# A change to a kernel

A Trainium2 kernel in raw Bass. Each change is traced through the code before it is run; then its result is given, and at the end why.

## The inputs

From the reference program:

~~~python
kernel_name = 'mk_hybrid_d1_jaxref_r8_2d2a67'
~~~

The reference program's inputs, by name, type and shape:

~~~text
L0_attn_a_q: float32 [16, 512, 128]
L0_attn_a_Wq: float32 [128, 128]
L0_attn_a_Wk: float32 [128, 128]
L0_attn_a_Wv: float32 [128, 128]
L0_attn_a_Wo: float32 [128, 128]
L0_attn_a_gamma: float32 [16]
L0_attn_b_norm_weight: float32 [128]
L0_attn_b_Lambda_re: float32 [32]
L0_attn_b_Lambda_im: float32 [32]
L0_attn_b_log_step: float32 [32]
L0_attn_b_B_re: float32 [32, 128]
L0_attn_b_B_im: float32 [32, 128]
L0_attn_b_C_re: float32 [128, 32]
L0_attn_b_C_im: float32 [128, 32]
L0_attn_b_D: float32 [128]
L0_ffn_ln_w: float32 [128]
L0_ffn_ln_b: float32 [128]
L0_ffn_Wqkv: float32 [1536, 128]
L0_ffn_Wout_l: float32 [128, 512]
L0_ffn_rt_q: float32 [1, 128]
L0_ffn_rt_kv: float32 [1, 128]
L0_ffn_gamma: float32 [128]
L0_ffn_Wq: float32 [512, 128]
L0_ffn_Wkv: float32 [1024, 128]
L0_ffn_Wout_h: float32 [128, 512]
L0_ffn_null_kv: float32 [2, 8, 64]
L0_ffn_null_q: float32 [128]
~~~

## The kernel

This version passes the check below. Parts that the changes do not touch are left out, as marked.

~~~python
from contextlib import ExitStack
import numpy as np
import concourse.bass as bass
from concourse import mybir
F32 = mybir.dt.float32
BF16 = mybir.dt.bfloat16
ALU = mybir.AluOpType
ACT = mybir.ActivationFunctionType
AX = mybir.AxisListType.X
P = 128
B, S, E = 16, 512, 128
NT = S // P
T = B * NT
BANK = 512
RH, RD = 16, 8
HEADS = [(u % 4) * 4 + u // 4 for u in range(RH)]
RCOLS = sum(P * (t + 1) for t in range(NT))
RDIAG = [P * t for t in range(NT)]
RREST = [0, 2 * BANK - P, 2 * BANK, BANK]
H, DH, W = 8, 64, 64
HP = H // 2
NQ, NKV = 64, 128
ITERS = 50
FETCH = 9.0 / 8.0
UNITS = 2 * NT
HU = H // 2
# ... lines 27 to 59 left out
def wait(e, sem, v):
    if isinstance(v, int) and v <= 0:
        return
    e.wait_ge(sem, v)
def apart(e):
    e.nop(nofuse=True)
def in_pairs(e, step):
    for i in range(B // 2):
        step(i)
# ... lines 69 to 85 left out
        self.e, self.sem, self.n = e, sem, 0
# ... lines 87 to 90 left out
def stage_rbf(nc, K, A):
    with ExitStack() as ctx:
        sb = lambda n, s, d=F32: ctx.enter_context(nc.sbuf_tensor("r_" + n, s, d))
        ps = lambda n, s, d=F32: ctx.enter_context(nc.psum_tensor("r_" + n, s, d))
        sem = Semaphores(nc, ctx, "r_")
# ... lines 96 to 110 left out
        ot = sb("ot", [P, S])
# ... lines 112 to 119 left out
        s_w = sem("w")
# ... lines 121 to 144 left out
        s_ot = sem("ot")
        s_wo = sem("wo")
        s_xa = sem("xa")
        s_bn = sem("bn")
        USES = 5
# ... lines 150 to 155 left out
        NORMS = 6 * RD
# ... lines 157 to 164 left out
        heads = HEADS
# ... lines 166 to 173 left out
        def _(sp):
            x_d = A["x"].rearrange("(t p) d -> p t d", p=P)
            for q in range(len(XQ) - 1):
                t = slice(XQ[q], XQ[q + 1])
                if q == 1:
                    sp.wait_ge(s_w, 16 * len(K["first"]))
                sp.dma_start(K["x"][:, t, :], x_d[:, t, :]).then_inc(s_x[q], 16)
            sp.wait_ge(s_one, 1)
            for o in range(2):
                for e in range(2):
                    at = NORMS + 3 * (1 - o)
                    sp.dma_start(rows_d[o, at:at + 3, e], ones[:]).then_inc(s_on, 16)
            sp.wait_ge(s_on, 16 * 4)
# ... lines 187 to 191 left out
            def batch(b, par):
                for o in range(2):
                    sp.wait_ge(s_p3, 3 * b + o + 1)
# ... lines 195 to 200 left out
                sp.wait_ge(s_p3, 3 * b + 3)
                for o in range(2):
                    for half in range(2):
                        at = NORMS + 3 * o
# ... lines 205 to 207 left out
                sp.wait_ge(s_wm, MAIN * (b + 1))
                sp.wait_ge(s_wn, SIDE * (b + 1))
                wait(sp, s_dg, PAIRS * (b - 1))
                wait(sp, s_of, PAIRS * (b - 1))
                if b == 0:
# ... lines 213 to 219 left out
                    for c in range(HH // 2):
                        sp.wait_ge(s_early[c], 16 * 4)
# ... lines 222 to 227 left out
                sp.wait_ge(s_ld[par], loaded(b))
            for b in range(B):
                batch(b, b % 2)
                if b == 1:
                    for dst, src in K["later"]:
                        sp.dma_start(dst, src).then_inc(s_late, 16)
            sp.wait_ge(s_late, 16 * len(K["later"]))
        @block.tensor
        def _(pe):
            def use(b, k):
                wait(pe, s_me, USES * b + k)
# ... lines 239 to 281 left out
            def values(b, par, q, piece):
                if piece == 0:
                    pe.wait_ge(s_mv, PAIRS * b + 2 * q + 2)
                    if q == 0:
                        pe.wait_ge(s_me, USES * (b + 1))
                        wait(pe, s_ot, b)
                for t, on in PIECES[piece]:
                    at, n, q0 = (RDIAG[t], P, P * t) if on else (RREST[t], P * t, 0)
# ... lines 290 to 302 left out
            def output(b, done):
                pe.wait_ge(s_ot, b + 1)
                pe.wait_ge(s_me, done)
                wait(pe, s_xa, b)
                for j in range(NT):
                    mm = nc.tensor.matmul(misc[:, j * P:(j + 1) * P], ot[:, j * P:(j + 1) * P], K["wo"][:],
                                          start=True, stop=True)
                mm.then_inc(s_wo, 1)
            pe.wait_ge(s_w, 16 * len(K["first"]))
# ... lines 312 to 331 left out
        def _(act):
            for dst, src in K["first"]:
                act.dma_start(dst, src).then_inc(s_w, 16)
# ... lines 335 to 339 left out
            def squares(b, o):
                act.wait_ge(s_mp, USES * b + 2 + o)
                nc.scalar.activation(sq[:, o, :], misc[:], ACT.Square).then_inc(s_sq, 1)
            def first_part(b, k):
                if k == 3:
                    act.wait_ge(s_mp, USES * b + k + 1)
# ... lines 346 to 351 left out
                nc.scalar.activation(dst, src, ACT.Copy, scale=(None, -2.0, 1.0, 1.0)[k]).then_inc(s_p1, 1)
            def leave_values(b):
                act.wait_ge(s_pv, 4 * (b + 1))
                wait(act, s_wo, b)
                nc.scalar.activation(ot[:], acc[:], ACT.Copy).then_inc(s_ot, 1)
            def leave(b, k):
# ... lines 358 to 362 left out
                act.wait_ge(s_mp, USES * b + k + 1)
                if k == 0:
                    nc.scalar.activation(zt[:], misc[:], ACT.Copy).then_inc(s_me, 1)
                else:
# ... lines 367 to 369 left out
                    nc.scalar.activation(vp[:, b % 2].rearrange("p j g (q c) -> p j g q c", q=4)[:, :, :, :, 0:RD],
                                         misc[:].rearrange("p (j g q d) -> p j g q d", j=NT, g=4, q=4),
                                         ACT.Copy).then_inc(s_me, 1)
            def exps(n, e, cols, ready, done):
                h = heads[2 * (n % PAIRS) + e]
                act.wait_ge(ready, n + 1)
                nc.scalar.activation(pr[:, n % RING, e, cols], dist[:, e, cols], ACT.Exp,
                                     scale=K["negc"][:, h:h + 1]).then_inc(done, 1)
# ... lines 378 to 397 left out
        def _(dve):
# ... lines 399 to 406 left out
            def scaled(tiles, k):
                link(nc.vector.tensor_scalar(rstd[:, tiles], K["mv"][:, tiles, 1], 1e-5, None, ALU.add))
                dve.wait_ge(s_sd, k)
                link(nc.vector.reciprocal(rstd[:, tiles], rstd[:, tiles]))
            def norm(b):
                wait(dve, s_mp, USES * (b - 1) + 1)
# ... lines 413 to 417 left out
            def second_rest(b, k):
                if k in (0, 4):
                    return
                src, first, left = ((misc[:], part[:, k - 1, 0, :], rest[:, k - 1, :]) if k < 3 else
# ... lines 422 to 426 left out
                dve.wait_ge(s_me, USES * b + k + 1)
# ... lines 428 to 430 left out
            def residual(b):
# ... lines 432 to 463 left out
            dve.wait_ge(s_w, 16 * len(K["first"]))
# ... lines 465 to 505 left out
def stage_scores(nc, K, tag):
    with ExitStack() as ctx:
        sb = lambda n, s, d=F32: ctx.enter_context(nc.sbuf_tensor(tag + "s_" + n, s, d))
        ps = lambda n, s, d=F32: ctx.enter_context(nc.psum_tensor(tag + "s_" + n, s, d))
        sem = Semaphores(nc, ctx, tag + "s_")
# ... lines 511 to 513 left out
        tp = ps("tp", [P, 2, BANK])
# ... lines 515 to 558 left out
        def _(act):
            act.wait_ge(s_d, 1)
            nc.scalar.activation(K["rstd"][:], K["rstd"][:], ACT.Sqrt).then_inc(s_a, 1)
            for b in range(B):
                act.wait_ge(s_t, b + 1)
                wait(act, s_s, b - 1)
                nc.scalar.activation(yt[:, b % 2, :], tp[:, b % 2, :], ACT.Copy).then_inc(s_te, 1)
# ... lines 566 to 569 left out
            nc.scalar.activation(K["srow"][:], rows[0:2 * B, :], ACT.Copy).then_inc(s_re, 1)
# ... lines 571 to 581 left out
        def _(pe):
            def turn(b):
                pe.wait_ge(s_y, b + 1)
                wait(pe, s_te, b - 1)
                for j in range(NT):
                    mm = nc.tensor.transpose(tp[:, b % 2, j * P:(j + 1) * P], K["y"][:, b * NT + j, :], K["ident"][:])
                mm.then_inc(s_t, 1)
# ... lines 589 to 592 left out
            turn(0)
            turn(1)
            pe.wait_ge(s_z, 2)
            for b in range(B):
                score(b)
                if b + 2 < B:
                    turn(b + 2)
        work.close()
        sem.end()
def stage_light(nc, K, tag, C=None):
    with ExitStack() as ctx:
        sb = lambda n, s, d=F32: ctx.enter_context(nc.sbuf_tensor(tag + "l_" + n, s, d))
        ps = lambda n, s, d=F32: ctx.enter_context(nc.psum_tensor(tag + "l_" + n, s, d))
        sem = Semaphores(nc, ctx, tag + "l_")
        PW = P + W
        z = sb("z", [P, NT, P])
        xt = sb("xt", [P, S])
        qt = sb("qt", [P, 2, HP, S])
        kt = sb("kt", [P, 2, HP, S])
        vv = sb("vv", [P, 2, NT, 2, 2, 2, DH])
        vs = sb("vs", [P, 2, NT, 2, 2, DH])
        nb = sb("nb", [P, 2, HU])
        sums = sb("sums", [P, 2, HU])
        rs = sb("rs", [P, 2, HU])
        p = sb("p", [P, 2, HU, PW])
        pn = sb("pn", [P, 2, HU * PW])
        pt = sb("pt", [P, 2, HU * PW])
        late = sb("late", [P, 2, 2 * P])
        ot = sb("ot", [P, 2, HP, P])
        ones = sb("ones", [P, W])
        none = sb("none", [P, 2 * W])
        sm = ps("sm", [P, 2, 2, BANK])
        tp = ps("tp", [P, BANK])
        xa = ps("xa", [P, 2, BANK])
        pj = ps("pj", [P, BANK])
        XS, XO = 2 * P, 2 * P
        SCALE = float(DH) ** -0.5
        s_i = sem("i")
# ... lines 631 to 637 stand in the diff
        s_rs = sem("rs")
# ... lines 639 to 644 stand in the diff
        s_w = sem("w")
        s_la = sem("la")
        s_sc = sem("sc")
        s_sk = sem("sk")
        s_sl = sem("sl")
        USES = 1 + 2 * HP + NT
        SEARCH = B - 4
        R2 = 2 * B
        LASTK = 2 * (NKV // 8) + 6
# ... lines 654 to 658 left out
        s_ta = sem("ta")
        s_to = sem("to")
        s_tt = sem("tt")
        s_pd = sem("pd")
        s_cn = sem("cn")
# ... lines 664 to 723 stand in the diff
                            r = slice(64 * e, 64 * e + 64)
                            nc.tensor.matmul(sm[64 * half:64 * half + 64, u % 2, e, 0:2 * PW]
                                             .rearrange("p (h k) -> p h k", h=2)[:, :, P:],
                                             ones[r, :], none[r, :].rearrange("p (h k) -> p h k", h=2),
                                             start=True, stop=True)
                for cc in range(2):
                    c = 2 * g + cc
                    for side in range(2):
                        for e in range(2):
                            r = slice(64 * e, 64 * e + 64)
                            for w in range(2):
                                at = i * P + W * w
                                if side and not (i > 0 if w == 0 else i < NT - 1):
                                    continue
                                k0, kn = (at + W * (2 * w - 1), W) if side else (i * P, P)
                                mm = nc.tensor.matmul(
# ... lines 740 to 766 stand in the diff
                        for e in range(2):
                            k = 2 * e + cc
                            nc.tensor.matmul(xa[64 * e:64 * e + 64, r, cc * P:(cc + 1) * P], vv[rows, par, i, cc, g, e, :],
                                             pt[rows, u % 2, k * P:(k + 1) * P], start=cc == 0, stop=False,
                                             skip_group_check=True)
                for half, j in ((0, i - 1), (1, i + 1)):
                    if not 0 <= j < NT:
                        continue
                    for cc in range(2):
                        rows = slice(64 * cc, 64 * cc + 64)
                        for e in range(2):
                            v = vs[rows, par, j, g, e, :] if cc == half else vv[rows, par, j, cc, g, e, :]
                            at = HU * P + e * P + half * W
                            mm = nc.tensor.matmul(xa[64 * e:64 * e + 64, cc, cc * P + half * W:cc * P + half * W + W], v,
# ... lines 781 to 810 stand in the diff
                for j in range(NT):
# ... lines 812 to 844 stand in the diff
                for k in heads:
                    ins = nc.scalar.activation(p[:, u % 2, k, :], sm[:, u % 2, k // 2, k % 2 * PW:(k % 2 + 1) * PW],
                                               ACT.Exp, bias=nb[:, u % 2, k:k + 1], accum_out=sums[:, u % 2, k:k + 1])
                if heads[-1] == HU - 1:
                    ins.then_inc(s_ex, 1)
            def waves(b):
                if b == ANGLES - 1:
                    nc.scalar.activation(C["dt"][:], K["log_step"][:], ACT.Exp).then_inc(s_ca, 1)
                if b == ANGLES + 1:
                    act.wait_ge(s_cn, 1)
                    nc.scalar.activation(C["mag"][:], C["t"][:], ACT.Exp).then_inc(s_ca, 1)
                if b == FRACTIONS - 1:
                    act.wait_ge(s_cn, SINES)
                    nc.scalar.activation(C["sin"][:], C["th"][:], ACT.Sin).then_inc(s_ca, 1)
                    nc.scalar.activation(C["cos"][:], C["n"][:], ACT.Sin).then_inc(s_ca, 1)
                    nc.scalar.preload_act_table_set("natural_log_exp_and_others")
            def route(k):
                act.wait_ge(s_sk, k + 1)
                nc.scalar.activation(K["shift"][:], K["shift"][:], ACT.Exp, accum_out=K["sum"][:]).then_inc(s_sl, 1)
# ... lines 864 to 918 stand in the diff
                g = u % 2
                nc.vector.tensor_tensor(ot[:, u // 2 % 2, 2 * g:2 * g + 2, :],
                                        xa[:, 0, 0:2 * P].rearrange("p (c q) -> p c q", q=P),
                                        late[:, u % 2, :].rearrange("p (c q) -> p c q", q=P), ALU.add).then_inc(s_oe, 1)
            def residual(t):
                dve.wait_ge(s_w, t + 1)
                nc.vector.tensor_tensor(K["x"][:, t, :], K["x"][:, t, :], xa[:, 1, XO:XO + P], ALU.add).then_inc(s_la, 1)
            def route_shift(k):
                wait(dve, s_sc, 2 * k)
                nc.vector.tensor_tensor(K["m"][:], K["smax"][:], K["na"][:], ALU.min).then_inc(s_sc, 1)
                dve.wait_ge(s_sc, 2 * k + 1)
                nc.vector.tensor_scalar(K["shift"][:], K["srow"][:], K["na"][:, 0:1], K["m"][:, 0:1],
                                        ALU.min, ALU.subtract).then_inc(s_sk, 1)
            def route_step(k):
                dve.wait_ge(s_sl, 2 * k + 2)
                nc.vector.scalar_tensor_tensor(K["na"][:], K["lns"][:], K["m"][:, 0:1],
                                               K["router_rows"][0:2 * B, 0:1], ALU.add, ALU.add).then_inc(s_sc, 1)
            def pick(k):
                R = K["router_rows"]
                half = 1 + NQ // 4
                wait(dve, s_tk, k)
                if k == 0:
                    dve.wait_ge(s_sc, 8 * SEARCH)
                    ins = nc.vector.tensor_scalar(picks[:], K["srow"][:], K["na"][:, 0:1], 0.0, ALU.subtract, ALU.min)
                elif k == half:
                    ins = nc.vector.tensor_scalar(some[:], picks[:], 0.0, None, ALU.is_lt)
                elif k == LASTK - 4:
                    ins = nc.vector.tensor_scalar(picks[:], picks[:], 0.0, None, ALU.is_lt)
                elif k == LASTK - 3:
                    ins = nc.vector.scalar_tensor_tensor(picks[:], some[:], R[0:R2, 3:4], picks[:], ALU.max, ALU.min)
                elif k == LASTK - 2:
                    dve.wait_ge(s_to, 1)
                    ins = nc.vector.tensor_tensor_scan(some[:], one[:], picks[:], 0.0, ALU.mult, ALU.add)
                elif k == LASTK - 1:
                    ins = nc.vector.scalar_tensor_tensor(some[:], some[:], R[0:R2, 2:3], picks[:], ALU.subtract, ALU.mult)
                elif k == LASTK:
                    ins = nc.vector.tensor_scalar(some[:], some[:], R[0:R2, 1:2], None, ALU.add)
                elif (k - (k > half)) % 2:
# ... lines 957 to 962 left out
            def constant(k):
# ... lines 964 to 1012 left out
                elif k == 23:
                    ins = v.tensor_scalar(c("bb"), K["b_x2"][:], C["fi"][:, 0:1], None, ALU.mult)
                elif k == 24:
                    ins = v.scalar_tensor_tensor(c("bb"), K["b_x1"][:], C["fr"][:, 0:1], c("bb"), ALU.mult, ALU.add)
                elif k in (25, 26):
                    to, x, f = (("g1", "c_x1", 2.0), ("g2", "c_x2", -2.0))[k - 25]
                    for q in range(P // NP):
                        r = slice(NP * q, NP * (q + 1))
                        ins = v.tensor_scalar(C[to][r, :], K[x][r, :], f * (-1) ** q, None, ALU.mult)
# ... lines 1022 to 1024 left out
                elif k == 28:
                    v.memset(C["cc"][:, 0:1], 1.0)
                    v.memset(C["ss"][:, 0:1], 0.0)
                    v.tensor_copy(c("ck"), c("cos"))
                    ins = v.tensor_copy(c("sk"), c("sin"))
                elif k == 29:
                    ins = v.tensor_scalar(c("dec"), c("dec"), C["mag"][:, 0:1], None, ALU.mult)
                elif k < CONSTANTS - 1:
                    n = 1 << (k - 30) // 3
                    cc, ss, tmp, ck, sk = (C[i] for i in ("cc", "ss", "tmp", "ck", "sk"))
# ... lines 1035 to 1042 left out
                        v.tensor_tensor(c("ck2"), sk[:], sk[:], ALU.mult)
                        ins = v.tensor_tensor(c("sk2"), ck[:], sk[:], ALU.mult)
                    else:
                        v.scalar_tensor_tensor(ck[:], ck[:], ck[:, 0:1], c("ck2"), ALU.mult, ALU.subtract)
                        ins = v.tensor_scalar(sk[:], c("sk2"), 2.0, None, ALU.mult)
# ... lines 1048 to 1081 stand in the diff
            def scaled(b):
                wait(pool, s_pp, USES * (b - 1) + 1)
# ... lines 1084 to 1091 stand in the diff
                for cols, at in ((slice(0, P), 0), (slice(P, PW), HU * P)):
                    w = cols.stop - cols.start
                    ins = nc.gpsimd.tensor_tensor(pn[:, u % 2, at:at + HU * w].rearrange("p (k c) -> p k c", k=HU),
                                                  p[:, u % 2, :, cols], r.broadcast_to([P, HU, w]), ALU.mult)
                ins.then_inc(s_nm, 1)
            scaled(0)
            nc.gpsimd.memset(ones[:], 1.0)
# ... lines 1099 to 1111 stand in the diff
    with ExitStack() as ctx:
        sb = lambda n, s, d=F32: ctx.enter_context(nc.sbuf_tensor(tag + "h_" + n, s, d))
        sem = Semaphores(nc, ctx, tag + "h_")
        GC = NQ + 1 + NKV
        K1 = NKV + 1
# ... lines 1117 to 1122 left out
        kt = sb("kt", [P, 2, HP, K1])
        vv = sb("vv", [P, 2, H, DH])
# ... lines 1125 to 1129 left out
        pt = sb("pt", [P, 2, HP, 2, NQ])
        pz = sb("pz", [HP, 2, 2, HP, NQ])
        ot = sb("ot", [P, 2, HP, NQ])
        hv = sb("hv", [NQ + 1, 2, E])
        st6 = sb("st6", [P, NT, 6])
        W_ = ctx.enter_context(nc.psum_tensor(tag + "h_ps", [P, 2, 4, BANK], F32))
# ... lines 1136 to 1162 left out
        v_s = sem("vs")
        s_out = sem("out")
        SCALE = float(DH) ** -0.5
# ... lines 1166 to 1168 left out
        def _(sp):
# ... lines 1170 to 1173 left out
            if out is not None:
                o_d = out.rearrange("(t p) d -> p t d", p=P)
                for b in range(B):
                    t = slice(NT * b, NT * (b + 1))
                    sp.wait_ge(v_x, b + 1)
                    sp.dma_start(o_d[:, t, :], K["x"][:, t, :]).then_inc(s_out, 16)
                sp.wait_ge(s_out, 16 * B)
            for q in range(4):
                sp.wait_ge(s_pl[q], 16)
        @block.tensor
        def _(pe):
# ... lines 1185 to 1204 left out
            def scores(b, e):
                if b < 2:
                    pe.wait_ge(s_i, b + 1)
                    pe.wait_ge(s_iv, 1)
                pe.wait_ge(a_q, b + 1)
                pe.wait_ge(a_k, b + 1)
                for c in range(HP):
                    mm = nc.tensor.matmul(W_[:, e, c // 2, c % 2 * K1:(c % 2 + 1) * K1],
                                          qp[:, e, 2 * c:2 * c + 2, :].rearrange("p h q -> p (h q)"), kt[:, e, c, :],
                                          start=True, stop=True)
                mm.then_inc(p_r, 1)
            def turn(b, e):
                pe.wait_ge(v_r, 2 * b + 2)
                pe.wait_ge(a_v, b + 1)
                wait(pe, v_x, b - 1)
                nc.tensor.transpose(W_[0:HP, e, 3, 0:P], pr[:, e, :, NKV], K["ident"][:])
                for c in range(HP):
                    mm = nc.tensor.transpose(W_[:, e, 2, c * P:(c + 1) * P], pr[:, e, c, 0:NKV], K["ident"][:])
                mm.then_inc(p_n, 1)
            def values(b, e):
                at = lambda o, c0, c1: W_[64 * o:64 * o + 64, e, 0, c0 * NQ:c1 * NQ]
# ... lines 1226 to 1236 left out
            def output(b, e):
                pe.wait_ge(a_ot, b + 1)
                for c in range(HP):
                    mm = nc.tensor.matmul(W_[0:NQ, e, 3, 0:E], ot[:, e, c, :], K["wout_h"][:, c * E:(c + 1) * E],
                                          start=(c == 0), stop=(c == HP - 1))
                mm.then_inc(p_h, 1)
# ... lines 1243 to 1267 left out
        def _(act):
            def tokens(b, e):
                act.wait_ge(p_g, b + 1)
                wait(act, p_v, b - 1)
                nc.scalar.activation(gx[:, e, :], W_[:, e, 1, 0:GC], ACT.Copy,
                                     scale=K["gam_h"][:, 0:1]).then_inc(a_x, 1)
            def queries(b, e):
# ... lines 1275 to 1280 left out
                nc.scalar.activation(q[64:P, :, 1, :], v[64:P], ACT.Copy).then_inc(a_q, 1)
            def keys(b, e):
                act.wait_ge(p_k, b + 1)
                nc.scalar.activation(kt[:, e, :, 0:NKV], W_[:, e, 0, :].rearrange("p (c k) -> p c k", c=HP),
                                     ACT.Copy).then_inc(a_k, 1)
            def contents(b, e):
                act.wait_ge(p_v, b + 1)
                nc.scalar.activation(vv[:, e], W_[:, e, 3, :].rearrange("p (h d) -> p h d", h=H), ACT.Copy).then_inc(a_v, 1)
            def exps(b, e):
                act.wait_ge(v_m, 2 * b + 2)
                for c in range(HP):
                    ins = nc.scalar.activation(pr[:, e, c, :], W_[:, e, c // 2, c % 2 * K1:(c % 2 + 1) * K1], ACT.Exp,
                                               bias=nb[:, e, c:c + 1], scale=SCALE, accum_out=sums[:, e, c:c + 1])
                ins.then_inc(a_e, 1)
            def turned(b, e):
                act.wait_ge(p_n, b + 1)
                nc.scalar.activation(pt[:, e].rearrange("p c o q -> p (c o q)"), W_[:, e, 2, :], ACT.Copy).then_inc(a_p, 1)
            def values(b, e):
                act.wait_ge(p_o, b + 1)
                nc.scalar.activation(ot[:, e], W_[:, e, 0, 0:HP * NQ].rearrange("p (c q) -> p c q", c=HP),
                                     ACT.Copy).then_inc(a_ot, 1)
# ... lines 1302 to 1314 left out
        def _(pool):
            def scaled(b, e):
                wait(pool, p_g, b - 1)
                t = slice(NT * b, NT * (b + 1))
                nc.gpsimd.tensor_tensor(yb[:, e], K["y"][:, t, :], K["rc"][:, t].unsqueeze(2).broadcast_to([P, NT, P]),
                                        ALU.mult).then_inc(s_y, 1)
# ... lines 1321 to 1327 left out
        def _(dve):
            def onehots(b, e):
                wait(dve, p_g, b - 1)
                place = lambda r: K["place"][:, :, r:r + 1]
# ... lines 1332 to 1334 left out
                nc.vector.tensor_tensor(g[:, e, :, NQ + 1:],
                                        K["iota"][:, NQ + 1:].unsqueeze(1).broadcast_to([P, NT, NKV]),
                                        place(b + B).broadcast_to([P, NT, NKV]), ALU.is_equal).then_inc(s_g, 1)
# ... lines 1338 to 1343 left out
            def maxima(b, e):
                dve.wait_ge(p_r, b + 1)
                nc.vector.tensor_reduce(mx[:, e].rearrange("p (a k) -> p a k", a=2),
                                        W_[:, e, 0:2, 0:2 * K1].rearrange("p a (k c) -> p a k c", k=2),
                                        AX, ALU.max).then_inc(v_m, 1)
                dve.wait_ge(v_m, 2 * b + 1)
                nc.vector.tensor_scalar(nb[:, e], mx[:, e], -SCALE, None, ALU.mult).then_inc(v_m, 1)
            def normalise(b, e):
                dve.wait_ge(a_e, b + 1)
                nc.vector.reciprocal(rs[:, e], sums[:, e]).then_inc(v_r, 1)
                dve.wait_ge(v_r, 2 * b + 1)
                nc.vector.tensor_tensor(pr[:, e], pr[:, e], rs[:, e].unsqueeze(2).broadcast_to([P, HP, K1]),
                                        ALU.mult).then_inc(v_r, 1)
# ... lines 1357 to 1366 left out
            def residual(b, e):
                dve.wait_ge(p_x, b + 1)
                xb = K["x"][:, NT * b:NT * (b + 1), :]
                nc.vector.tensor_tensor(xb, xb, W_[:, e, 2, :].rearrange("p (j d) -> p j d", j=NT), ALU.add).then_inc(v_x, 1)
# ... lines 1371 to 1405 left out
def stage_ssm(nc, K, C):
    with ExitStack() as ctx:
        sb = lambda n, s, d=F32: ctx.enter_context(nc.sbuf_tensor("s_" + n, s, d))
        ps = lambda n, s, d=F32: ctx.enter_context(nc.psum_tensor("s_" + n, s, d))
        sem = Semaphores(nc, ctx, "s_")
# ... lines 1411 to 1433 left out
        tp = ps("tp", [P, 2, BANK])
# ... lines 1435 to 1448 left out
        s_w = sem("w")
# ... lines 1450 to 1471 left out
        def _(dve):
# ... lines 1473 to 1488 left out
            def rotate(q):
                dve.wait_ge(s_x, q + 1)
                wait(dve, s_w, q)
                v.tensor_tensor(t1[:], xx[:, 0, :], C["cc"][:], ALU.mult)
                v.tensor_tensor(t2[:], xx[:, 1, :], C["ss"][:], ALU.mult).then_inc(s_r, 1)
            def scan(q):
                dve.wait_ge(s_w, q + 1)
                v.tensor_tensor_scan(wo[:], C["dec"][:], wi[:], 0.0, ALU.mult, ALU.add).then_inc(s_s, 1)
            def back(q):
# ... lines 1498 to 1500 left out
                v.tensor_tensor(v2[:, q % 2], wo[:], C["ss"][:], ALU.mult).then_inc(s_v, 1)
            def residual(q):
                dve.wait_ge(s_y, q + 1)
                dve.wait_ge(s_h, q + 1)
                xb = K["x"][:, tiles(q), :]
                v.tensor_tensor(xb, xb, yy[:].rearrange("p e (j d) -> p (e j) d", j=NT), ALU.add).then_inc(s_o, 1)
# ... lines 1507 to 1556 left out
        def _(act):
# ... lines 1558 to 1561 left out
            a(bbt[:], xx[:, 0, 0:P], ACT.Copy).then_inc(s_bt, 1)
# ... lines 1563 to 1576 left out
            def leave(q):
                act.wait_ge(s_t, q + 1)
                wait(act, s_y, q - UT + 1)
                a(ut[:, q % UT], tp[:], ACT.Copy, scale=K["norm_w"][:, 0:1]).then_inc(s_te, 1)
# ... lines 1581 to 1583 left out
            def leave_result(q, e):
                act.wait_ge(s_yt, 2 * q + e + 1)
                wait(act, s_sc, 2 * q + e - 1)
                a(yt[:, e], ty[:], ACT.Copy).then_inc(s_ye, 1)
# ... lines 1588 to 1613 left out
            a(K["srow"][:], srow[0:2 * B, :], ACT.Copy).then_inc(s_re, 1)
# ... lines 1615 to 1629 left out
        def _(pe):
            nc.tensor.transpose(xx[:, 0, 0:P], C["bb"][:], K["ident"][:]).then_inc(s_b, 1)
            def turn(q):
                pe.wait_ge(s_un, q + 1)
                wait(pe, s_te, q)
                for e in range(2):
                    for j in range(NT):
                        mm = nc.tensor.transpose(tp[:, e, j * P:(j + 1) * P], un[:, q % 2, NT * e + j, :], K["ident"][:])
                mm.then_inc(s_t, 1)
# ... lines 1639 to 1648 left out
            def outputs(q):
                pe.wait_ge(s_v, q + 1)
                wait(pe, s_o, q)
                for w, g in ((v1, C["g1"]), (v2, C["g2"])):
                    for j in range(NT):
                        for e in range(2):
                            r, at = slice(64 * e, 64 * e + 64), slice(j * P, (j + 1) * P)
                            nc.tensor.matmul(yy[:, e, at], w[r, q % 2, at], g[r, :], start=w is v1 and j == 0, stop=False,
                                             skip_group_check=True)
                for j in range(NT):
                    for e in range(2):
                        at = slice(j * P, (j + 1) * P)
# ... lines 1661 to 1692 left out
def program(nc, A, out):
    with ExitStack() as ctx:
        sb = lambda n, s, d=F32: ctx.enter_context(nc.sbuf_tensor("k_" + n, s, d))
        K = {"x": sb("x", [P, T, E]), "mv": sb("mv", [P, T, 2])}
# ... lines 1697 to 1729 left out
        K["place"] = sb("place", [P, NT, 2 * B])
# ... lines 1731 to 1734 left out
        C = {n: sb("c_" + n, [P, 1]) for n in ("dt", "mag", "th", "n", "sin", "cos", "t", "lr", "li", "den",
# ... lines 1736 to 1796 left out
~~~

## The check

Each version is built for the chip and then run in the instruction-level simulator with its race detector on. The run must end, and the outputs must be finite and agree with the reference within bounds. A version can fail by a data race, a semaphore race, a deadlock, NaN or inf, wrong values, a read of memory that it has not written, or a refusal by the build. The simulator fills memory that was never written with NaN and refuses most reads of bytes that still belong to an earlier tile.

## Change 1, to the kernel above

~~~diff
--- before.py
+++ after.py
@@ -631,7 +631,7 @@
         s_z = sem("z")
         s_pp = sem("pp")
         s_pe = sem("pe")
-        s_vs = sem("vs")
+        s_vs = [sem("vs0"), sem("vs1")]
         s_sm = sem("sm")
         s_nb = sem("nb")
         s_ex = sem("ex")
@@ -639,6 +639,7 @@
         s_nm = sem("nm")
         s_t = sem("t")
         s_pt = sem("pt")
+        s_ps = sem("ps")
         s_pv = sem("pv")
         s_ov = sem("ov")
         s_oe = sem("oe")
@@ -664,60 +665,59 @@
         s_ca = sem("ca")
         ANGLES, FRACTIONS, SINES = 1, 4, 11
         CONSTANTS = 31 + 3 * 9
-        EARLY = (0, 2, 4, 5, 7, 8, 10, 11)
-        LATE = (1, 3, None, 6, None, 9, None, 12)
         work = ctx.enter_context(ExitStack())
         block = work.enter_context(nc.Block())
-        def near(b, par, u, k):
-            v = u + k
-            if v < 0:
-                return b - 1, 1 - par, v + UNITS
-            if v >= UNITS:
-                return b + 1, 1 - par, v - UNITS
-            return b, par, v
-        def exists(b, u, k):
-            return not (isinstance(b, int) and (b * UNITS + u + k < 0 or b * UNITS + u + k >= B * UNITS))
+        def place(n):
+            return n // UNITS, n // UNITS % 2, n % UNITS
         def bank(b, k):
-            return (pj[:], tp[:], xa[:, 0, :], xa[:, 1, :])[k % 4 if isinstance(b, int) and b == 0 else 0]
+            if b == 0:
+                return (pj[:], tp[:], xa[:, 0, :], xa[:, 1, :])[k % 4]
+            return tp[:] if k == 0 else pj[:]
         @block.sync
         def _(sp):
             def batch(b, par):
-                sp.wait_ge(s_pe, USES * (b + 1))
-                apart(sp)
                 wait(sp, s_pv, UNITS * (b - 1))
-                apart(sp)
-                sp.dma_start(vs[0:64, par], vv[64:P, par, :, 0]).then_inc(s_vs, 16)
-                sp.dma_start(vs[64:P, par], vv[0:64, par, :, 1]).then_inc(s_vs, 16)
-                sp.wait_ge(s_vs, 32 * (b + 1))
-                apart(sp)
-            in_pairs(sp, lambda i: [batch(2 * i + e, e) for e in range(2)])
+                for h in range(2):
+                    j = slice(2 * h, 2 * h + 2)
+                    sp.wait_ge(s_pe, USES * (b + 1) - 2 + 2 * h)
+                    sp.dma_start(vs[0:64, par, j], vv[64:P, par, j, 0]).then_inc(s_vs[h], 16)
+                    sp.dma_start(vs[64:P, par, j], vv[0:64, par, j, 1]).then_inc(s_vs[h], 16)
+                for h in range(2):
+                    sp.wait_ge(s_vs[h], 32 * (b + 1))
+            for b in range(B):
+                batch(b, b % 2)
             sp.wait_ge(s_tk, LASTK + 1)
             sp.dma_start(K["place_d"][:], some[0:B, :]).then_inc(s_pd, 16)
             sp.wait_ge(s_pd, 16)
         @block.tensor
         def _(pe):
-            def use(b, par, k):
-                first = isinstance(b, int) and b == 0
+            def use(b, k):
                 at = bank(b, k)
-                wait(pe, s_pe, max(k - 3, min(k, 1)) if first else USES * b + k)
+                if b == 0:
+                    wait(pe, s_pe, max(k - 3, min(k, 1)))
+                elif k:
+                    pe.wait_ge(s_pe, USES * b + k)
+                else:
+                    wait(pe, s_pt, UNITS * (b - 1))
+                    pe.wait_ge(s_pe, USES * (b - 1) + 10)
                 if k == 0:
                     pe.wait_ge(s_z, b + 1)
                     for j in range(NT):
                         mm = nc.tensor.transpose(at[:, j * P:(j + 1) * P], z[:, j, :], K["ident"][:])
                 elif k <= 2 * HP:
-                    mm = nc.tensor.matmul(at, K["wqkv"][:, (k - 1) * P:k * P], xt[:], start=True, stop=True)
+                    c = (k - 1) // 2 + (k - 1) % 2 * HP
+                    mm = nc.tensor.matmul(at, K["wqkv"][:, c * P:(c + 1) * P], xt[:], start=True, stop=True)
                 else:
                     j = k - 1 - 2 * HP
                     mm = nc.tensor.matmul(at, xt[:, j * P:(j + 1) * P], K["wqkv"][:, 2 * H * DH:3 * H * DH],
                                           start=True, stop=True)
                 mm.then_inc(s_pp, 1)
-            def scores(b, par, u):
-                n = UNITS * b + u
+            def scores(n):
+                b, par, u = place(n)
                 i, g = u // 2, u % 2
                 if u < 2:
-                    pe.wait_ge(s_pe, USES * b + 1 + HP + 2 * (u + 1))
+                    pe.wait_ge(s_pe, USES * b + 5 + 4 * u)
                 wait(pe, s_ex, n - 1)
-                apart(pe)
                 for half, there in ((0, i > 0), (1, i < NT - 1)):
                     if not there:
                         for e in range(2):
@@ -740,27 +740,29 @@
                                     sm[64 * w:64 * w + 64, u % 2, e, cc * PW + P * side:cc * PW + P * side + kn],
                                     qt[r, par, c, at:at + W], kt[r, par, c, k0:k0 + kn], start=True, stop=True)
                 mm.then_inc(s_sm, 1)
-            def turn(b, par, u):
-                n = UNITS * b + u
+            def turn(n):
+                b, par, u = place(n)
+                if u == 0 and b + 1 < B:
+                    pe.wait_ge(s_pe, USES * (b + 1) + 1)
                 pe.wait_ge(s_nm, n + 1)
                 wait(pe, s_pt, n)
                 for k in range(HU):
                     nc.tensor.transpose(tp[:, k * P:(k + 1) * P], pn[:, u % 2, k * P:(k + 1) * P], K["ident"][:])
-                wait(pe, s_oe, n)
+                wait(pe, s_oe, n - n % 2)
                 for k in range(HU // 2):
                     mm = nc.tensor.transpose(xa[:, 0, XS + k * P:XS + (k + 1) * P],
                                              pn[:, u % 2, (HU + k) * P:(HU + k + 1) * P], K["ident"][:])
                 mm.then_inc(s_t, 1)
-            def values(b, par, u):
-                n = UNITS * b + u
+            def values(n):
+                b, par, u = place(n)
                 i, g = u // 2, u % 2
-                if u == 0:
-                    pe.wait_ge(s_vs, 32 * (b + 1))
+                if u % 2 == 0 and u < 4:
+                    pe.wait_ge(s_vs[u // 2], 32 * (b + 1))
                 if u % 2 == 0:
                     wait(pe, s_la, NT * b + i)
                 wait(pe, s_oe, n)
                 pe.wait_ge(s_pt, n + 1)
-                apart(pe)
+                pe.wait_ge(s_ps, n - n % 2 + 2)
                 for cc in range(2):
                     for r in range(2):
                         rows = slice(64 * r, 64 * r + 64)
@@ -781,30 +783,46 @@
                                                   pt[rows, u % 2, at:at + W], start=False, stop=True,
                                                   skip_group_check=True)
                 mm.then_inc(s_pv, 1)
-            def output(t, tpar):
-                pe.wait_ge(s_oe, 2 * t + 2)
-                for c in range(HP):
-                    mm = nc.tensor.matmul(xa[:, 1, XO:XO + P], ot[:, tpar, c, :], K["wout_l"][:, c * P:(c + 1) * P],
+            def output(t, half):
+                if half == 0:
+                    pe.wait_ge(s_oe, 2 * t + 2)
+                for c in (2 * half, 2 * half + 1):
+                    mm = nc.tensor.matmul(xa[:, 1, XO:XO + P], ot[:, t % 2, c, :], K["wout_l"][:, c * P:(c + 1) * P],
                                           start=(c == 0), stop=(c == HP - 1))
-                mm.then_inc(s_w, 1)
-            for k in range(USES):
-                use(0, 0, k)
+                if half == 1:
+                    mm.then_inc(s_w, 1)
+            for k in range(1 + 2 * HP):
+                use(0, k)
             pe.wait_ge(s_i, 1)
-            scores(0, 0, 0)
-            scores(0, 0, 1)
-            def slot(b, par, u):
-                last = isinstance(b, int) and b == B - 1
-                if exists(b, u, 2):
-                    scores(*near(b, par, u, 2))
-                if exists(b, u, -1):
-                    values(*near(b, par, u, -1))
-                if not last:
-                    use(b + 1, 1 - par, EARLY[u])
-                turn(b, par, u)
-                if u % 2 == 0 and exists(b, u, -2):
-                    output(NT * b + u // 2 - 1, (u // 2 - 1) % 2)
-                if LATE[u] is not None and not last:
-                    use(b + 1, 1 - par, LATE[u])
+            scores(0)
+            scores(1)
+            for k in range(1 + 2 * HP, USES):
+                use(0, k)
+            use(1, 0)
+            scores(2)
+            scores(3)
+            def step(t):
+                b, i = t // NT, t % NT
+                more = b + 1 < B
+                if more:
+                    use(b + 1, 3 * i + 1)
+                turn(2 * t)
+                if t:
+                    output(t - 1, 0)
+                if more:
+                    use(b + 1, 3 * i + 2)
+                if t:
+                    output(t - 1, 1)
+                turn(2 * t + 1)
+                if more:
+                    use(b + 1, 3 * i + 3)
+                if i == NT - 1 and b + 2 < B:
+                    use(b + 2, 0)
+                values(2 * t)
+                if t + 2 < T:
+                    scores(2 * t + 4)
+                    scores(2 * t + 5)
+                values(2 * t + 1)
             def places():
                 pe.wait_ge(s_tk, LASTK + 1)
                 pe.wait_ge(s_pe, USES * B)
@@ -812,33 +830,36 @@
                     mm = nc.tensor.transpose(pj[:, j * R2:(j + 1) * R2], some[:, j * P:(j + 1) * P],
                                              K["ident"][0:R2, 0:R2])
                 mm.then_inc(s_tt, 1)
-            in_pairs(pe, lambda i: [slot(2 * i + e, e, u) for e in range(2) for u in range(UNITS)])
+            for t in range(T):
+                step(t)
             places()
-            values(B - 1, 1, UNITS - 1)
+            output(T - 1, 0)
             output(T - 1, 1)
         @block.scalar
         def _(act):
-            def leave(b, par, k):
+            def leave(b, k):
+                par = b % 2
                 act.wait_ge(s_pp, USES * b + k + 1)
                 at = bank(b, k)
                 if k == 0:
                     ins = nc.scalar.activation(xt[:], at, ACT.Identity, scale=K["ln_w"][:, 0:1],
                                                bias=K["ln_b"][:, 0:1])
-                elif k <= HP:
-                    ins = nc.scalar.activation(qt[:, par, k - 1, :], at, ACT.Copy, scale=SCALE)
                 elif k <= 2 * HP:
-                    ins = nc.scalar.activation(kt[:, par, k - 1 - HP, :], at, ACT.Copy)
+                    if k % 2:
+                        ins = nc.scalar.activation(qt[:, par, k // 2, :], at, ACT.Copy, scale=SCALE)
+                    else:
+                        ins = nc.scalar.activation(kt[:, par, k // 2 - 1, :], at, ACT.Copy)
                 else:
                     ins = nc.scalar.activation(vv[:, par, k - 1 - 2 * HP].rearrange("p c g e d -> p c g (e d)"),
                                                at.rearrange("p (g c d) -> p c g d", g=2, c=2), ACT.Copy)
                 ins.then_inc(s_pe, 1)
-            def leave_late(b, par, u):
-                n = UNITS * b + u
+            def leave_late(n):
+                u = n % UNITS
                 act.wait_ge(s_pv, n + 1)
                 wait(act, s_oe, n - 1)
                 nc.scalar.activation(late[:, u % 2, :], xa[:, 1, 0:2 * P], ACT.Copy).then_inc(s_ov, 1)
-            def exps(b, par, u, heads):
-                n = UNITS * b + u
+            def exps(n, heads):
+                u = n % UNITS
                 if heads[0] == 0:
                     act.wait_ge(s_nb, n + 1)
                     wait(act, s_nm, n - 1)
@@ -864,55 +885,72 @@
                 act.wait_ge(s_sl, 2 * k + 1)
                 nc.scalar.activation(K["lns"][:], K["sum"][:], ACT.Ln).then_inc(s_sl, 1)
             nc.scalar.preload_act_table_set("natural_log_exp_and_others")
-            for k in range(USES):
-                leave(0, 0, k)
-            exps(0, 0, 0, (0, 1, 2, 3))
-            def slot(b, par, u):
-                last = isinstance(b, int) and b == B - 1
-                if u == 0 and exists(b, u, -1):
-                    leave(b, par, LATE[-1])
-                elif LATE[u - 1] is not None and u and not last:
-                    leave(b + 1, 1 - par, LATE[u - 1])
-                if exists(b, u, 1):
-                    exps(*near(b, par, u, 1), (0, 1))
-                if exists(b, u, -1):
-                    leave_late(*near(b, par, u, -1))
-                if exists(b, u, 1):
-                    exps(*near(b, par, u, 1), (2, 3))
-                if not last:
-                    leave(b + 1, 1 - par, EARLY[u])
-                if b < SEARCH and u % 2 == 0:
-                    route(4 * b + u // 2)
-                if C and u == 2 and b < FRACTIONS:
-                    waves(b)
-                if b == SEARCH and u == 0:
+            for k in range(1 + 2 * HP):
+                leave(0, k)
+            exps(0, (0, 1, 2, 3))
+            leave(0, 9)
+            leave(0, 10)
+            exps(1, (0, 1, 2, 3))
+            leave(0, 11)
+            leave(0, 12)
+            leave(1, 0)
+            def step(t):
+                b, i = t // NT, t % NT
+                more = b + 1 < B
+                soon = t + 1 < T
+                if soon:
+                    exps(2 * t + 2, (0,))
+                if t:
+                    leave_late(2 * t - 1)
+                if t == NT * SEARCH:
                     act.wait_ge(s_tk, 1)
                     nc.scalar.activation(picks[:], picks[:], ACT.Exp).then_inc(s_ta, 1)
-            in_pairs(act, lambda i: [slot(2 * i + e, e, u) for e in range(2) for u in range(UNITS)])
+                if soon:
+                    exps(2 * t + 2, (1, 2))
+                if more:
+                    leave(b + 1, 3 * i + 1)
+                if soon:
+                    exps(2 * t + 2, (3,))
+                    exps(2 * t + 3, (0, 1))
+                if more:
+                    leave(b + 1, 3 * i + 2)
+                if soon:
+                    exps(2 * t + 3, (2, 3))
+                if more:
+                    leave(b + 1, 3 * i + 3)
+                if i == NT - 1 and b + 2 < B:
+                    leave(b + 2, 0)
+                leave_late(2 * t)
+                if t < NT * SEARCH:
+                    route(t)
+                if C and i == 1 and b < FRACTIONS:
+                    waves(b)
+            for t in range(T):
+                step(t)
+            leave_late(2 * T - 1)
             act.wait_ge(s_tt, 1)
             nc.scalar.activation(K["place"][:], pj[:, 0:NT * R2].rearrange("p (j r) -> p j r", j=NT), ACT.Copy)
-            leave_late(B - 1, 1, UNITS - 1)
         @block.vector
         def _(dve):
-            def maxima(b, par, u):
-                n = UNITS * b + u
+            def maxima(n):
+                b, par, u = place(n)
                 dve.wait_ge(s_sm, n + 1)
                 wait(dve, s_ex, n - 1)
                 nc.vector.tensor_reduce(nb[:, u % 2, :], sm[:, u % 2, :, 0:2 * PW].rearrange("p a (k c) -> p a k c", k=2),
                                         AX, ALU.max, negate=True).then_inc(s_nb, 1)
-            def reciprocals(b, par, u):
-                n = UNITS * b + u
+            def reciprocals(n):
+                b, par, u = place(n)
                 dve.wait_ge(s_ex, n + 1)
                 wait(dve, s_nm, n - 1)
                 nc.vector.reciprocal(rs[:, u % 2, :], sums[:, u % 2, :]).then_inc(s_rs, 1)
-            def leave_turned(b, par, u):
-                n = UNITS * b + u
+            def leave_turned(n):
+                b, par, u = place(n)
                 dve.wait_ge(s_t, n + 1)
                 wait(dve, s_pv, n - 1)
-                nc.vector.tensor_copy(pt[:, u % 2, 0:HU * P], tp[:])
-                nc.vector.tensor_copy(pt[:, u % 2, HU * P:], xa[:, 0, XS:XS + 2 * P]).then_inc(s_pt, 1)
-            def leave_values(b, par, u):
-                n = UNITS * b + u
+                nc.vector.tensor_copy(pt[:, u % 2, HU * P:], xa[:, 0, XS:XS + 2 * P]).then_inc(s_ps, 1)
+                nc.vector.tensor_copy(pt[:, u % 2, 0:HU * P], tp[:]).then_inc(s_pt, 1)
+            def leave_values(n):
+                b, par, u = place(n)
                 dve.wait_ge(s_ov, n + 1)
                 if u % 2 == 0:
                     wait(dve, s_w, NT * b + u // 2 - 1)
@@ -1048,34 +1086,51 @@
                 else:
                     ins = v.tensor_scalar(C["ss"][:], C["ss"][:], sign[:, 1:2], None, ALU.mult)
                 ins.then_inc(s_cn, 1)
-            maxima(0, 0, 0)
-            maxima(0, 0, 1)
-            reciprocals(0, 0, 0)
-            def slot(b, par, u):
-                if b < SEARCH:
-                    if u % 2 == 0:
-                        route_shift(4 * b + u // 2)
-                    else:
-                        route_step(4 * b + u // 2)
-                if exists(b, u, 2):
-                    maxima(*near(b, par, u, 2))
-                if exists(b, u, -1):
-                    leave_values(*near(b, par, u, -1))
-                if exists(b, u, 1):
-                    reciprocals(*near(b, par, u, 1))
-                leave_turned(b, par, u)
-                if u % 2 == 0 and exists(b, u, -2):
-                    residual(NT * b + u // 2 - 1)
-                n = UNITS * (b - SEARCH) + u
-                if n >= 0:
-                    for k in range(3 * n // 2, min(3 * (n + 1) // 2, LASTK + 1)):
-                        pick(k)
-                if C and ANGLES <= b < FRACTIONS and (b - ANGLES) * UNITS + u < SINES:
-                    constant((b - ANGLES) * UNITS + u)
-                if C and b >= FRACTIONS and (b - FRACTIONS) * UNITS + u < CONSTANTS - SINES:
-                    constant(SINES + (b - FRACTIONS) * UNITS + u)
-            in_pairs(dve, lambda i: [slot(2 * i + e, e, u) for e in range(2) for u in range(UNITS)])
-            leave_values(B - 1, 1, UNITS - 1)
+            maxima(0)
+            maxima(1)
+            reciprocals(0)
+            reciprocals(1)
+            def step(t):
+                soon = t + 1 < T
+                first = 3 * (t - NT * SEARCH)
+                finding = 0 <= first <= LASTK
+                if soon:
+                    maxima(2 * t + 2)
+                    maxima(2 * t + 3)
+                if 0 < t <= NT * SEARCH:
+                    route_step(t - 1)
+                if t:
+                    leave_values(2 * t - 1)
+                if t < NT * SEARCH:
+                    route_shift(t)
+                if finding:
+                    pick(first)
+                leave_turned(2 * t)
+                if soon:
+                    reciprocals(2 * t + 2)
+                if t:
+                    residual(t - 1)
+                if finding:
+                    pick(first + 1)
+                leave_turned(2 * t + 1)
+                if soon:
+                    reciprocals(2 * t + 3)
+                if finding:
+                    pick(first + 2)
+                k = 2 * (t - NT * ANGLES)
+                if C and NT * ANGLES <= t < NT * FRACTIONS and k < SINES:
+                    constant(k)
+                    if k + 1 < SINES:
+                        constant(k + 1)
+                k = SINES + 2 * (t - NT * FRACTIONS)
+                if C and t >= NT * FRACTIONS and k < CONSTANTS:
+                    constant(k)
+                    if k + 1 < CONSTANTS:
+                        constant(k + 1)
+                leave_values(2 * t)
+            for t in range(T):
+                step(t)
+            leave_values(2 * T - 1)
             residual(T - 1)
         @block.gpsimd
         def _(pool):
@@ -1084,8 +1139,8 @@
                 t = bass.ds(b * NT, NT)
                 nc.gpsimd.tensor_tensor(z[:], K["y"][:, t, :],
                                         K["r2"][:, t].unsqueeze(2).broadcast_to([P, NT, P]), ALU.mult).then_inc(s_z, 1)
-            def normalise(b, par, u):
-                n = UNITS * b + u
+            def normalise(n):
+                u = n % UNITS
                 pool.wait_ge(s_rs, n + 1)
                 wait(pool, s_t, n - 1)
                 r = rs[:, u % 2, :].unsqueeze(2)
@@ -1099,13 +1154,14 @@
             nc.gpsimd.memset(one[:], 1.0).then_inc(s_to, 1)
             nc.gpsimd.memset(none[:], -1e9 / DH).then_inc(s_i, 1)
             scaled(1)
-            normalise(0, 0, 0)
-            def slot(b, par, u):
-                if exists(b, u, 1):
-                    normalise(*near(b, par, u, 1))
-                if u == 5 and not (isinstance(b, int) and b >= B - 2):
-                    scaled(b + 2)
-            in_pairs(pool, lambda i: [slot(2 * i + e, e, u) for e in range(2) for u in range(UNITS)])
+            normalise(0)
+            normalise(1)
+            for t in range(T):
+                if t + 1 < T:
+                    normalise(2 * t + 2)
+                    normalise(2 * t + 3)
+                if t % NT == 1 and t // NT + 2 < B:
+                    scaled(t // NT + 2)
         work.close()
         sem.end()
 def stage_heavy(nc, K, tag, stats, out=None):
~~~

### Trace

1. Hunks in diff order.
- Semaphores: `s_vs` becomes a list of two and `s_ps` is new.
- Helpers: `near`, `exists`, `EARLY` and `LATE` go. `place(n)` arrives, and for b>0 `bank` gives tp for k=0, otherwise pj.
- sync: the `vs` copies are split into j halves, and the nops go.
- tensor: waits change in `use`, `scores`, `turn` and `values`. Projection order interleaves q and k, `output` is halved, and `step(t)` replaces `slot`.
- scalar: `leave` is remapped and the step order is new.
- vector: `leave_turned` copies xa's part first and raises `s_ps`. The step order, picks and constants are regrouped.
- gpsimd: `normalise` runs two units per step.

2. Constants. USES = 1+8+4 = 13, UNITS = 8, T = 64, HU = 4. PSUM holds sm 4 banks, tp 1, xa 2 and pj 1, so 8 in all, unchanged.

3. Projection mapping. In `use`, `c = (k - 1) // 2 + (k - 1) % 2 * HP` gives k=1→0, 2→4, 7→3, 8→7. `leave` writes `qt[k // 2]` for odd k (1→0, 7→3) and `kt[k // 2 - 1]` for even k (2→0, 8→3). These agree. Unit 0 needs c=0,1, so leaves 1..4 and a count of 5. Unit 1 needs leaves 5..8 and a count of 9. `USES * b + 5 + 4 * u` gives exactly 5 and 9.

4. Does tp get two users at once? `use(1,0)` waits `s_pe` ≥ 10, which covers leave(0,9), the previous tp reader. `use(2,0)` in step 3 waits `s_pt` ≥ 8, so leave_turned(7) has finished with tp. `turn(0)` waits `s_pe` ≥ 14 and `turn(8)` waits ≥ 27, meaning leave(1,0) and leave(2,0) have read tp. For b=15 no further `use(·,0)` exists, and `b + 1 < B` skips the wait. tp is closed.

5. xt has a single buffer. leave(2,0) overwrites it after `s_pp` ≥ 27, which follows use(1,12), the last reader; the Trainium skill's TensorE page says matmuls complete in program order. use(2,1) waits `s_pe` ≥ 27. z: `scaled(2)` waits `s_pp` ≥ 14, so use(1,0) has read it. Both hold.

6. Bank xa0 holds value sums in columns 0:256 and turned weights in 256:512. The skill's PSUM page makes any two engines on one bank and quadrant a collision, so columns do not help.
- `turn(2t)` waits `s_oe` ≥ 2t, so leave_values(2t-1) has finished. `turn(2t+1)` has the same bound, and no `values` lies between the two turns.
- `turn(2t+1)` also waits `s_pt` ≥ 2t+1. That is the second copy of leave_turned(2t); the first, reading xa, is ahead of it on the strict FIFO Vector queue and raises `s_ps`.
- `values(2t)` waits `s_ps` ≥ 2t+2, so both xa copies are done before its start flag clears the bank's bits.
- `values(2t+1)` waits `s_oe` ≥ 2t+1, so the reader of the previous unit has gone.
Does moving the increment uncover one copy? DVE completion in queue order answers the turn's wait, while the values path uses `s_ps` itself.

7. Bank xa1. `output(t-1,0)` waits `s_oe` ≥ 2t, and leave_values(2t-1) waited `s_ov` ≥ 2t, so the Scalar read is over. Between the halves PE issues only use(b+1,3i+2) into pj; no start flag hits xa1, so c=2,3 accumulate onto c=0,1. `values(2t)` waits `s_la` ≥ t, hence residual(t-1) has read. leave_late(2t) follows `s_pv`, after that residual. Closed.

8. Batch 0 banks: `max(k - 3, min(k, 1))` for k=9 requires 6 (leave 5, tp) and for k=12 requires 9 (leave 8, pj). turn(0) then requires 14, covering leaves 10 and 11 in xa. pj in later batches is serialised by `USES * b + k`.

9. vs and vv. Half 0 waits 13b+11, so leaves 9 and 10 (j=0,1) are done; half 1 waits 13b+13. values u=0 reads vs j=1, under `s_vs[0]`; u=2 reads j=2 and waits `s_vs[1]`; i=2 and i=3 stay covered. Could two batches' increments mix? SP waits for both halves at 32(b+1) before the next batch, so every wait is for a full total. Overwriting vs for b waits `s_pv` ≥ 8(b-1). leave(b+1,9) overwrites vv behind a PE count that follows batch b-1's values, which had waited for the copies.

10. SBUF ping-pong. exps(n) waits `s_nm` ≥ n-1; normalise(n) waits `s_t` ≥ n-1; leave_turned(n) waits `s_pv` ≥ n-1; scores(n) waits `s_ex` ≥ n-1. Each refers to unit n-2, matching u%2. ot uses t%2, equal to u//2%2 since NT is even, and leave_values waits `s_w` ≥ t-1.

11. Deadlock, first trips. Prologue: scores(2) needs exps(0), which Scalar issues after leave(0,8). Step 0: use(1,1), turn(0), then use(1,2) needs leave(1,1), after exps(2,(1,2)); exps(2) needs maxima(2), from the prologue's scores(2). turn(1) frees leave_turned(1), behind reciprocals(2) needing exps(2,(3,)), which is ahead of leave(1,2). values(0) → leave_late(0) → leave_values(0) → values(1). Before leave_values(0), reciprocals(3) needs exps(3), which precedes leave_late(0). No cycle.

12. Step 1: turn(2) needs leave_values(1), behind route_step(0), behind Scalar's route(0) at the end of step 0. leave_late(1) follows exps(4,(0,)), which needs maxima(4) and normalise(2). residual(0) needs output(0,1), behind use(1,5), behind leave(1,4); Scalar reaches it. Step 3: use(2,0) needs leave_turned(7), and DVE's reciprocals(8) needs exps(8), whose scores were issued in step 2. Steady state is free.

13. Router. route_shift(k) waits 2k and route_step(47) runs at t=48, making `s_sc` 96 = 8·SEARCH before pick(0). Scalar's wait for `s_tk` at t=48 sits after leave_late(95), which pick(0)'s predecessor needs. LASTK = 38: t=48..60 picks 0..38, exactly 39.

14. Constants: t=4..9 issues 0..10, t=16..39 issues 11..57. waves at t=1, 9, 13 need `s_cn` 1 and 11, reached at t=4 and t=9. Two constants now stand adjacent; the head of `constant`, where its own-chain wait would be, is left out, so nothing printed decides against it.

15. Tail. t=63: `more` and `soon` are false, and values(126) and values(127) run. `places` waits `s_pe` ≥ 208 = all leaves, with pj free. leave_late(127) precedes Scalar's `s_tt` wait. output(63,·) needs `s_oe` 128, then residual(63). All terminate.

16. The riskiest access is the PE write of xa0 sums while Vector may still read turned weights; `pe.wait_ge(s_ps, n - n % 2 + 2)` closes it. The remaining doubt is the adjacent constants. The forecast is a pass.

Verdict before the run: it passes the check (chance of passing: 86 in 100).

### Result

The version passed the check. It also gave the right result on a Trainium2 chip.

## Why change 1 passed

A near version deadlocked:

~~~text
DeadlockException: Deadlock detected!
simulate(): machine quiescent with 20 timeline(s) still parked — deadlock:
  Core 0: PE waits for DVE, DVE waits for PE.
  Core 0: PE is stuck at I-8862 (Matmult, kernel.py:752): f1l_oe (Sem164) is 0 and must be >= 1. DVE I-16750 (TensorTensor, kernel.py:956) would add 1, but comes 4 instructions after I-16744, where DVE is stuck; 127 more instructions would add to
~~~

From that version to this one:

~~~diff
--- before.py
+++ after.py
@@ -640,4 +640,5 @@
         s_t = sem("t")
         s_pt = sem("pt")
+        s_ps = sem("ps")
         s_pv = sem("pv")
         s_ov = sem("ov")
@@ -748,5 +749,5 @@
                 for k in range(HU):
                     nc.tensor.transpose(tp[:, k * P:(k + 1) * P], pn[:, u % 2, k * P:(k + 1) * P], K["ident"][:])
-                wait(pe, s_oe, n)
+                wait(pe, s_oe, n - n % 2)
                 for k in range(HU // 2):
                     mm = nc.tensor.transpose(xa[:, 0, XS + k * P:XS + (k + 1) * P],
@@ -762,4 +763,5 @@
                 wait(pe, s_oe, n)
                 pe.wait_ge(s_pt, n + 1)
+                pe.wait_ge(s_ps, n - n % 2 + 2)
                 for cc in range(2):
                     for r in range(2):
@@ -946,6 +948,6 @@
                 dve.wait_ge(s_t, n + 1)
                 wait(dve, s_pv, n - 1)
-                nc.vector.tensor_copy(pt[:, u % 2, 0:HU * P], tp[:])
-                nc.vector.tensor_copy(pt[:, u % 2, HU * P:], xa[:, 0, XS:XS + 2 * P]).then_inc(s_pt, 1)
+                nc.vector.tensor_copy(pt[:, u % 2, HU * P:], xa[:, 0, XS:XS + 2 * P]).then_inc(s_ps, 1)
+                nc.vector.tensor_copy(pt[:, u % 2, 0:HU * P], tp[:]).then_inc(s_pt, 1)
             def leave_values(n):
                 b, par, u = place(n)
~~~

The place most likely to break is step 0 on the tensor queue: `turn(1)` is issued before `values(0)`. On Vector, `leave_turned(1)` comes before `leave_values(0)`, the first instruction to raise `s_oe`.

In the near version `wait(pe, s_oe, n)` makes `turn(1)` ask for 1. `leave_values(0)` can give that only after `leave_turned(1)`, which waits for `s_t` ≥ 2 from `turn(1)`. `values(0)`, which it also needs through `leave_late(0)`, sits behind `turn(1)` on PE. The message fits: PE is stuck at a Matmult because `f1l_oe` is 0 and must be ≥ 1, and the Vector TensorTensor that would raise it comes 4 instructions after the one where DVE is stuck, likely in `leave_turned(1)`.

`n - n % 2` lowers the wait to 0 for unit 1 and 2t for each pair, which `leave_values(2t-1)` meets. Bank xa0 then holds the odd unit's turned weights when `values(2t)` starts, so `pe.wait_ge(s_ps, n - n % 2 + 2)` holds the sums back until both xa copies are finished. The xa copy now goes first and raises `s_ps`. The skill's PSUM page makes a TensorE write and a Vector read of one bank and quadrant a collision, whatever the columns. The wait cycle itself comes from the code and the message.

The trace in hindsight. The forecast was right. Step 6 decided it: both turns of a pair ask only for `s_oe` ≥ 2t, and `values(2t)` asks for `s_ps` ≥ 2t+2. Step 11 ran step 0 and found no cycle, though it did not spell out that `turn(1)` waits for 0, the exact point where the near version stopped. Step 14 left the adjacent constants open because the head of `constant` is left out; the pass and the correct chip result settle that they gave right values in these runs. Step 13 counts `s_tk` through parts of `pick` that are left out.

To carry over. When a change issues two units' transposes before either unit's sums, check that the second transpose's wait does not need work queued behind it on either engine, and that the sums still wait for both reads of the shared bank.
